# LayerNorm statistics: per-tile aggregation replaced by one batched join on GpSimd, with the norm chain's queueing adjusted

A Trainium2 kernel in Tile, reviewed for correctness before it was run.

## The reference

~~~python
import numpy as np
import jax
import jax.numpy as jnp
def _softmax(x, axis=-1):
    return jax.nn.softmax(x, axis=axis)
def _gelu(x):
    return jax.nn.gelu(x, approximate=True)
def _silu(x):
    return jax.nn.silu(x)
def _sigmoid(x):
    return jax.nn.sigmoid(x)
def _layernorm(x, axis=-1, eps=1e-05):
    m = jnp.mean(x, axis=axis, keepdims=True)
    v = jnp.var(x, axis=axis, keepdims=True)
    return (x - m) / jnp.sqrt(v + eps)
def _scatter_add(tgt, idx, src, axis=0):
    return tgt.at[idx].add(src)
def _segment_sum(src, seg, n):
    return jax.ops.segment_sum(src, seg, n)
kernel_name = 'mk_xattn_seq_d2_seqx_r4_93c8c7'
def setup_inputs(seed: int=0):
    np.random.seed(seed)
    _w = jnp.asarray
    def _rec_inputs():
        import jax
        import jax.numpy as jnp
        _rk = jax.random.key(seed)
        x = -0.0001233 + 1 * jax.random.normal(jax.random.fold_in(_rk, 1), (4, 512, 320), jnp.float32)
        _lenS = 512 - jax.random.randint(jax.random.fold_in(_rk, 7), (4,), 0, max(1, 512 // 4) + 1, jnp.int32)
        _lenS2 = 1601 - jax.random.randint(jax.random.fold_in(_rk, 8), (4,), 0, max(1, 1601 // 4) + 1, jnp.int32)
        _ctx_768P = jax.random.normal(jax.random.fold_in(_rk, 11), (4, 16, 192), jnp.float32)
        _ctx_768c = jax.random.dirichlet(jax.random.fold_in(_rk, 511), 0.3 * jnp.ones((16,), jnp.float32), (4, 1601))
        _ctx_768t = jnp.einsum('bsk,bkd->bsd', _ctx_768c, _ctx_768P)
        _ctx_768t = _ctx_768t * jax.lax.rsqrt(jnp.mean(jnp.square(_ctx_768t)) + 1e-12) * 0.953939
        ctx_768 = 0.00272024 + 0.999456 * (_ctx_768t + 0.3 * jax.random.normal(jax.random.fold_in(_rk, 611), (4, 1601, 192), jnp.float32))
        return (x, ctx_768)
    x, ctx_768 = _rec_inputs()
    def _L0_xattn_setup():
        import jax, jax.numpy as jnp
        import numpy as np
        D = 320
        H = 20
        DH = D // H
        CTX = 192
        FF_IN = 4 * D
        EPS = 1e-05
        def _ln(x, g, b):
            m = jnp.mean(x, axis=-1, keepdims=True)
            v = jnp.mean(jnp.square(x - m), axis=-1, keepdims=True)
            return (x - m) * jax.lax.rsqrt(v + EPS) * g + b
        def _attn(x, ctx, wq, wk, wv, wo, bo, heads):
            b, n, _ = x.shape
            j = ctx.shape[1]
            dh = wq.shape[1] // heads
            scale = dh ** (-0.5)
            q = (x @ wq).reshape(b, n, heads, dh).transpose(0, 2, 1, 3)
            k = (ctx @ wk).reshape(b, j, heads, dh).transpose(0, 2, 1, 3)
            v = (ctx @ wv).reshape(b, j, heads, dh).transpose(0, 2, 1, 3)
            sim = jnp.einsum('bhid,bhjd->bhij', q, k) * scale
            a = jax.nn.softmax(sim, axis=-1)
            out = jnp.einsum('bhij,bhjd->bhid', a, v)
            out = out.transpose(0, 2, 1, 3).reshape(b, n, heads * dh)
            return out @ wo + bo
        key = jax.random.key(seed)
        ks = jax.random.split(key, 24)
        r = lambda k, shp, s: jax.random.normal(k, shp, dtype=jnp.float32) * s
        d = {'x': r(ks[0], (8, 256, D), 1.0), 'context': r(ks[1], (8, 77, CTX), 1.0), 'heads': H, 'n1_g': jnp.ones((D,), jnp.float32), 'n1_b': jnp.zeros((D,), jnp.float32), 'q1': r(ks[2], (D, D), D ** (-0.5)), 'k1': r(ks[3], (D, D), D ** (-0.5)), 'v1': r(ks[4], (D, D), D ** (-0.5)), 'o1_w': r(ks[5], (D, D), D ** (-0.5)), 'o1_b': jnp.zeros((D,), jnp.float32), 'n2_g': jnp.ones((D,), jnp.float32), 'n2_b': jnp.zeros((D,), jnp.float32), 'q2': r(ks[6], (D, D), D ** (-0.5)), 'k2': r(ks[7], (CTX, D), CTX ** (-0.5)), 'v2': r(ks[8], (CTX, D), CTX ** (-0.5)), 'o2_w': r(ks[9], (D, D), D ** (-0.5)), 'o2_b': jnp.zeros((D,), jnp.float32), 'n3_g': jnp.ones((D,), jnp.float32), 'n3_b': jnp.zeros((D,), jnp.float32), 'ff_w1': r(ks[10], (D, 2 * FF_IN), D ** (-0.5)), 'ff_b1': jnp.zeros((2 * FF_IN,), jnp.float32), 'ff_w2': r(ks[11], (FF_IN, D), FF_IN ** (-0.5)), 'ff_b2': jnp.zeros((D,), jnp.float32)}
        return d
    _L0_xattn_all = _L0_xattn_setup()
    _L0_xattn_in = {k: v for k, v in _L0_xattn_all.items() if k in ('n1_g', 'n1_b', 'q1', 'k1', 'v1', 'o1_w', 'o1_b', 'n2_g', 'n2_b', 'q2', 'k2', 'v2', 'o2_w', 'o2_b', 'n3_g', 'n3_b', 'ff_w1', 'ff_b1', 'ff_w2', 'ff_b2')}
    del _L0_xattn_all
    def _L1_xattn_setup():
        import jax, jax.numpy as jnp
        import numpy as np
        D = 320
        H = 20
        DH = D // H
        CTX = 192
        FF_IN = 4 * D
        EPS = 1e-05
        def _ln(x, g, b):
            m = jnp.mean(x, axis=-1, keepdims=True)
            v = jnp.mean(jnp.square(x - m), axis=-1, keepdims=True)
            return (x - m) * jax.lax.rsqrt(v + EPS) * g + b
        def _attn(x, ctx, wq, wk, wv, wo, bo, heads):
            b, n, _ = x.shape
            j = ctx.shape[1]
            dh = wq.shape[1] // heads
            scale = dh ** (-0.5)
            q = (x @ wq).reshape(b, n, heads, dh).transpose(0, 2, 1, 3)
            k = (ctx @ wk).reshape(b, j, heads, dh).transpose(0, 2, 1, 3)
            v = (ctx @ wv).reshape(b, j, heads, dh).transpose(0, 2, 1, 3)
            sim = jnp.einsum('bhid,bhjd->bhij', q, k) * scale
            a = jax.nn.softmax(sim, axis=-1)
            out = jnp.einsum('bhij,bhjd->bhid', a, v)
            out = out.transpose(0, 2, 1, 3).reshape(b, n, heads * dh)
            return out @ wo + bo
        key = jax.random.key(seed)
        ks = jax.random.split(key, 24)
        r = lambda k, shp, s: jax.random.normal(k, shp, dtype=jnp.float32) * s
        d = {'x': r(ks[0], (8, 256, D), 1.0), 'context': r(ks[1], (8, 77, CTX), 1.0), 'heads': H, 'n1_g': jnp.ones((D,), jnp.float32), 'n1_b': jnp.zeros((D,), jnp.float32), 'q1': r(ks[2], (D, D), D ** (-0.5)), 'k1': r(ks[3], (D, D), D ** (-0.5)), 'v1': r(ks[4], (D, D), D ** (-0.5)), 'o1_w': r(ks[5], (D, D), D ** (-0.5)), 'o1_b': jnp.zeros((D,), jnp.float32), 'n2_g': jnp.ones((D,), jnp.float32), 'n2_b': jnp.zeros((D,), jnp.float32), 'q2': r(ks[6], (D, D), D ** (-0.5)), 'k2': r(ks[7], (CTX, D), CTX ** (-0.5)), 'v2': r(ks[8], (CTX, D), CTX ** (-0.5)), 'o2_w': r(ks[9], (D, D), D ** (-0.5)), 'o2_b': jnp.zeros((D,), jnp.float32), 'n3_g': jnp.ones((D,), jnp.float32), 'n3_b': jnp.zeros((D,), jnp.float32), 'ff_w1': r(ks[10], (D, 2 * FF_IN), D ** (-0.5)), 'ff_b1': jnp.zeros((2 * FF_IN,), jnp.float32), 'ff_w2': r(ks[11], (FF_IN, D), FF_IN ** (-0.5)), 'ff_b2': jnp.zeros((D,), jnp.float32)}
        return d
    _L1_xattn_all = _L1_xattn_setup()
    _L1_xattn_in = {k: v for k, v in _L1_xattn_all.items() if k in ('n1_g', 'n1_b', 'q1', 'k1', 'v1', 'o1_w', 'o1_b', 'n2_g', 'n2_b', 'q2', 'k2', 'v2', 'o2_w', 'o2_b', 'n3_g', 'n3_b', 'ff_w1', 'ff_b1', 'ff_w2', 'ff_b2')}
    del _L1_xattn_all
    return {'x': x, 'ctx_768': ctx_768, 'L0_xattn_n1_g': _L0_xattn_in['n1_g'], 'L0_xattn_n1_b': _L0_xattn_in['n1_b'], 'L0_xattn_q1': _L0_xattn_in['q1'], 'L0_xattn_k1': _L0_xattn_in['k1'], 'L0_xattn_v1': _L0_xattn_in['v1'], 'L0_xattn_o1_w': _L0_xattn_in['o1_w'], 'L0_xattn_o1_b': _L0_xattn_in['o1_b'], 'L0_xattn_n2_g': _L0_xattn_in['n2_g'], 'L0_xattn_n2_b': _L0_xattn_in['n2_b'], 'L0_xattn_q2': _L0_xattn_in['q2'], 'L0_xattn_k2': _L0_xattn_in['k2'], 'L0_xattn_v2': _L0_xattn_in['v2'], 'L0_xattn_o2_w': _L0_xattn_in['o2_w'], 'L0_xattn_o2_b': _L0_xattn_in['o2_b'], 'L0_xattn_n3_g': _L0_xattn_in['n3_g'], 'L0_xattn_n3_b': _L0_xattn_in['n3_b'], 'L0_xattn_ff_w1': _L0_xattn_in['ff_w1'], 'L0_xattn_ff_b1': _L0_xattn_in['ff_b1'], 'L0_xattn_ff_w2': _L0_xattn_in['ff_w2'], 'L0_xattn_ff_b2': _L0_xattn_in['ff_b2'], 'L1_xattn_n1_g': _L1_xattn_in['n1_g'], 'L1_xattn_n1_b': _L1_xattn_in['n1_b'], 'L1_xattn_q1': _L1_xattn_in['q1'], 'L1_xattn_k1': _L1_xattn_in['k1'], 'L1_xattn_v1': _L1_xattn_in['v1'], 'L1_xattn_o1_w': _L1_xattn_in['o1_w'], 'L1_xattn_o1_b': _L1_xattn_in['o1_b'], 'L1_xattn_n2_g': _L1_xattn_in['n2_g'], 'L1_xattn_n2_b': _L1_xattn_in['n2_b'], 'L1_xattn_q2': _L1_xattn_in['q2'], 'L1_xattn_k2': _L1_xattn_in['k2'], 'L1_xattn_v2': _L1_xattn_in['v2'], 'L1_xattn_o2_w': _L1_xattn_in['o2_w'], 'L1_xattn_o2_b': _L1_xattn_in['o2_b'], 'L1_xattn_n3_g': _L1_xattn_in['n3_g'], 'L1_xattn_n3_b': _L1_xattn_in['n3_b'], 'L1_xattn_ff_w1': _L1_xattn_in['ff_w1'], 'L1_xattn_ff_b1': _L1_xattn_in['ff_b1'], 'L1_xattn_ff_w2': _L1_xattn_in['ff_w2'], 'L1_xattn_ff_b2': _L1_xattn_in['ff_b2']}
def reference(x, ctx_768, L0_xattn_n1_g, L0_xattn_n1_b, L0_xattn_q1, L0_xattn_k1, L0_xattn_v1, L0_xattn_o1_w, L0_xattn_o1_b, L0_xattn_n2_g, L0_xattn_n2_b, L0_xattn_q2, L0_xattn_k2, L0_xattn_v2, L0_xattn_o2_w, L0_xattn_o2_b, L0_xattn_n3_g, L0_xattn_n3_b, L0_xattn_ff_w1, L0_xattn_ff_b1, L0_xattn_ff_w2, L0_xattn_ff_b2, L1_xattn_n1_g, L1_xattn_n1_b, L1_xattn_q1, L1_xattn_k1, L1_xattn_v1, L1_xattn_o1_w, L1_xattn_o1_b, L1_xattn_n2_g, L1_xattn_n2_b, L1_xattn_q2, L1_xattn_k2, L1_xattn_v2, L1_xattn_o2_w, L1_xattn_o2_b, L1_xattn_n3_g, L1_xattn_n3_b, L1_xattn_ff_w1, L1_xattn_ff_b1, L1_xattn_ff_w2, L1_xattn_ff_b2):
    import jax
    import jax.numpy as jnp
    def _L0_xattn_ref(x, context, heads, n1_g, n1_b, q1, k1, v1, o1_w, o1_b, n2_g, n2_b, q2, k2, v2, o2_w, o2_b, n3_g, n3_b, ff_w1, ff_b1, ff_w2, ff_b2):
        import jax, jax.numpy as jnp
        import numpy as np
        D = 320
        H = 20
        DH = D // H
        CTX = 192
        FF_IN = 4 * D
        EPS = 1e-05
        def _ln(x, g, b):
            m = jnp.mean(x, axis=-1, keepdims=True)
            v = jnp.mean(jnp.square(x - m), axis=-1, keepdims=True)
            return (x - m) * jax.lax.rsqrt(v + EPS) * g + b
        def _attn(x, ctx, wq, wk, wv, wo, bo, heads):
            b, n, _ = x.shape
            j = ctx.shape[1]
            dh = wq.shape[1] // heads
            scale = dh ** (-0.5)
            q = (x @ wq).reshape(b, n, heads, dh).transpose(0, 2, 1, 3)
            k = (ctx @ wk).reshape(b, j, heads, dh).transpose(0, 2, 1, 3)
            v = (ctx @ wv).reshape(b, j, heads, dh).transpose(0, 2, 1, 3)
            sim = jnp.einsum('bhid,bhjd->bhij', q, k) * scale
            a = jax.nn.softmax(sim, axis=-1)
            out = jnp.einsum('bhij,bhjd->bhid', a, v)
            out = out.transpose(0, 2, 1, 3).reshape(b, n, heads * dh)
            return out @ wo + bo
        h1 = _ln(x, n1_g, n1_b)
        x = _attn(h1, h1, q1, k1, v1, o1_w, o1_b, heads) + x
        h2 = _ln(x, n2_g, n2_b)
        x = _attn(h2, context, q2, k2, v2, o2_w, o2_b, heads) + x
        h3 = _ln(x, n3_g, n3_b)
        proj = h3 @ ff_w1 + ff_b1
        a, g = jnp.split(proj, 2, axis=-1)
        ff = a * jax.nn.gelu(g, approximate=False) @ ff_w2 + ff_b2
        return ff + x
    def _L1_xattn_ref(x, context, heads, n1_g, n1_b, q1, k1, v1, o1_w, o1_b, n2_g, n2_b, q2, k2, v2, o2_w, o2_b, n3_g, n3_b, ff_w1, ff_b1, ff_w2, ff_b2):
        import jax, jax.numpy as jnp
        import numpy as np
        D = 320
        H = 20
        DH = D // H
        CTX = 192
        FF_IN = 4 * D
        EPS = 1e-05
        def _ln(x, g, b):
            m = jnp.mean(x, axis=-1, keepdims=True)
            v = jnp.mean(jnp.square(x - m), axis=-1, keepdims=True)
            return (x - m) * jax.lax.rsqrt(v + EPS) * g + b
        def _attn(x, ctx, wq, wk, wv, wo, bo, heads):
            b, n, _ = x.shape
            j = ctx.shape[1]
            dh = wq.shape[1] // heads
            scale = dh ** (-0.5)
            q = (x @ wq).reshape(b, n, heads, dh).transpose(0, 2, 1, 3)
            k = (ctx @ wk).reshape(b, j, heads, dh).transpose(0, 2, 1, 3)
            v = (ctx @ wv).reshape(b, j, heads, dh).transpose(0, 2, 1, 3)
            sim = jnp.einsum('bhid,bhjd->bhij', q, k) * scale
            a = jax.nn.softmax(sim, axis=-1)
            out = jnp.einsum('bhij,bhjd->bhid', a, v)
            out = out.transpose(0, 2, 1, 3).reshape(b, n, heads * dh)
            return out @ wo + bo
        h1 = _ln(x, n1_g, n1_b)
        x = _attn(h1, h1, q1, k1, v1, o1_w, o1_b, heads) + x
        h2 = _ln(x, n2_g, n2_b)
        x = _attn(h2, context, q2, k2, v2, o2_w, o2_b, heads) + x
        h3 = _ln(x, n3_g, n3_b)
        proj = h3 @ ff_w1 + ff_b1
        a, g = jnp.split(proj, 2, axis=-1)
        ff = a * jax.nn.gelu(g, approximate=False) @ ff_w2 + ff_b2
        return ff + x
    x = _L0_xattn_ref(x, ctx_768, 20, L0_xattn_n1_g, L0_xattn_n1_b, L0_xattn_q1, L0_xattn_k1, L0_xattn_v1, L0_xattn_o1_w, L0_xattn_o1_b, L0_xattn_n2_g, L0_xattn_n2_b, L0_xattn_q2, L0_xattn_k2, L0_xattn_v2, L0_xattn_o2_w, L0_xattn_o2_b, L0_xattn_n3_g, L0_xattn_n3_b, L0_xattn_ff_w1, L0_xattn_ff_b1, L0_xattn_ff_w2, L0_xattn_ff_b2)
    x = _L1_xattn_ref(x, ctx_768, 20, L1_xattn_n1_g, L1_xattn_n1_b, L1_xattn_q1, L1_xattn_k1, L1_xattn_v1, L1_xattn_o1_w, L1_xattn_o1_b, L1_xattn_n2_g, L1_xattn_n2_b, L1_xattn_q2, L1_xattn_k2, L1_xattn_v2, L1_xattn_o2_w, L1_xattn_o2_b, L1_xattn_n3_g, L1_xattn_n3_b, L1_xattn_ff_w1, L1_xattn_ff_b1, L1_xattn_ff_w2, L1_xattn_ff_b2)
    return x
_drawn_inputs = setup_inputs
def setup_inputs(seed=0):
    import zlib
    import numpy as np
    out = dict(_drawn_inputs(seed))
    spreads = {'L0_xattn_n1_g': (1.0, 0.2),
     'L0_xattn_n1_b': (0.0, 0.1),
     'L0_xattn_o1_b': (0.0, 0.1),
     'L0_xattn_n2_g': (1.0, 0.2),
     'L0_xattn_n2_b': (0.0, 0.33),
     'L0_xattn_o2_b': (0.0, 0.1),
     'L0_xattn_n3_g': (1.0, 0.2),
     'L0_xattn_n3_b': (0.0, 0.1),
     'L0_xattn_ff_b1': (0.0, 0.1),
     'L0_xattn_ff_b2': (0.0, 0.1),
     'L1_xattn_n1_g': (1.0, 0.2),
     'L1_xattn_n1_b': (0.0, 0.1),
     'L1_xattn_o1_b': (0.0, 0.1),
     'L1_xattn_n2_g': (1.0, 0.6),
     'L1_xattn_n2_b': (0.0, 0.63),
     'L1_xattn_o2_b': (0.0, 0.1),
     'L1_xattn_n3_g': (1.0, 0.2),
     'L1_xattn_n3_b': (0.0, 0.1),
     'L1_xattn_ff_b1': (0.0, 0.1),
     'L1_xattn_ff_b2': (0.0, 0.1)}
    factors = {}
    for name, (base, spread) in spreads.items():
        noise = np.random.default_rng([zlib.crc32(name.encode()), seed]).standard_normal(out[name].shape)
        drawn = base * np.exp(spread * noise) if base else spread * noise
        out[name] = jnp.asarray(drawn.astype(out[name].dtype))
    for name, factor in factors.items():
        out[name] = (out[name] * factor).astype(out[name].dtype)
    return out
~~~

## The kernel before

This version passed the check below.

Parts that the change does not touch are left out, as marked.

~~~python
from collections import deque
from contextlib import ExitStack
import concourse.bass as bass
import concourse.tile as tile
from concourse import mybir
from concourse.masks import make_identity
from concourse._compat import with_exitstack
F32 = mybir.dt.float32
F32R = mybir.dt.float32r
I32 = mybir.dt.int32
AF = mybir.ActivationFunctionType
ALU = mybir.AluOpType
AX = mybir.AxisListType
PSUM = bass.MemoryType.PSUM
B, N, D = 4, 512, 320
S2, CTX = 1601, 192
H, DH = 20, 16
FF = 4 * D
L = 2
EPS = 1e-5
P = 128
NQ = N // P
G, HG = 5, 4
GD = HG * DH
SLOT = 32
GT = GD // SLOT
VW = DH + 1
NC2 = (S2 + P - 1) // P
DK = [(0, 0, 112), (1, 112, 112), (2, 224, 96)]
CK = [(0, 0, 96), (1, 96, 96)]
KB = CTX // 32
QT = (NC2 - 1) * 32
TAIL = S2 - 4 * QT
PIECE = (QT + 32) // 4
NHC = FF // P
AHEAD = 8
PARTS = [(0, 2 * HG), (2 * HG, H)]
FK = [(0, 0, P), (1, P, P)]
REST = D - 2 * P
NAMES = (
    "n1_g n1_b q1 k1 v1 o1_w o1_b n2_g n2_b q2 k2 v2 o2_w o2_b n3_g n3_b ff_w1 ff_b1 ff_w2 ff_b2"
).split()
class Pace:
# ... lines 44 to 63 left out
    def see(self, r):
# ... lines 65 to 75 left out
        if kind == "InstMatmult":
            (b,) = banks
            mode = tuple(i.tile_size or (P, P))
            if mode != self.mode:
                self.at["PE"] = max([self.at["PE"], *self.tiles.values()]) + 0.25
                self.tiles, self.mode = {}, mode
            pos = tuple(i.tile_position or (0, 0))
            self.at["PE"] = max(self.at["PE"], self.opens.get(b, 0.0) + 0.1)
            one = i.ins[0].dtype == F32R
# ... lines 85 to 106 left out
def kernel_body(ctx: ExitStack, tc: tile.TileContext, x, context, ws, out):
    nc = tc.nc
    dma = nc.sync.dma_start
    const = ctx.enter_context(tc.tile_pool(name="const", bufs=1))
    wpool = ctx.enter_context(tc.tile_pool(name="weights", bufs=1))
    one = ctx.enter_context(tc.tile_pool(name="one", bufs=1))
    two = ctx.enter_context(tc.tile_pool(name="two", bufs=2))
    three = ctx.enter_context(tc.tile_pool(name="three", bufs=3))
    dram = ctx.enter_context(tc.tile_pool(name="dram", bufs=1, space=bass.MemoryType.DRAM))
    ps = ctx.enter_context(tc.tile_pool(name="ps", bufs=1, space=PSUM))
    pace_of = Pace()
    see = pace_of.see
    def bank(name, shape=(P, 512)):
        i = pace_of.first()
        t = ps.tile(list(shape), F32, tag=f"bank{i}", name=name)
# ... lines 122 to 124 left out
    ident = const.tile([P, P], F32, name="ident")
    make_identity(nc, ident)
    mvs = [const.tile([P, 6, 2], F32, name=f"mv{i}") for i in range(2)]
    for mv in mvs:
        nc.gpsimd.memset(mv[:, NQ:], 1.0)
    columns_of = const.tile([P, NC2 * H * VW + SLOT - VW], F32, name="vals")
    nc.gpsimd.memset(columns_of, 1.0)
    vals = columns_of[:, : NC2 * H * VW].rearrange("p (c h w) -> p c h w", h=H, w=VW)
    nmax = [const.tile([P, (HG + 1) * NQ], F32, name=f"nmax{i}") for i in range(2)]
    for nm in nmax:
        nc.gpsimd.memset(nm[:, HG * NQ :], 0.0)
    kbuf = [const.tile([P, 4 * QT + P], F32, name=f"kT{i}") for i in range(4)]
    qbuf = [const.tile([P, 2, 2, N // 2], F32, name=f"q{i}") for i in range(5)]
    mrows = [const.tile([P, N], F32, name=f"m{i}") for i in range(2)]
    for m in mrows:
        nc.gpsimd.memset(m, 0.0)
    units_of = const.tile([P, P], F32, name="units")
    nc.gpsimd.memset(units_of, 1.0)
    fill = qbuf[3][:, 0].rearrange("p e n -> p (e n)")
    see(nc.vector.memset(fill, 1.0))
    W3 = 3 * 112
    xrows = [const.tile([P, NQ * D + W3 - D], F32, name=f"x{b}") for b in range(B)]
    for xr in xrows:
        nc.gpsimd.memset(xr[:, NQ * D :], 0.0)
    xs = [xr[:, : NQ * D].rearrange("p (t d) -> p t d", d=D) for xr in xrows]
    loaded = {}
    def load_x(b):
        src = x[b].rearrange("(c p) d -> p c d", p=P)
        def part(t):
            dma(out=xs[b][:, t], in_=src[:, t])
            loaded[b] = clock["round"] if t == NQ - 1 else 1 << 30
        return [lambda t=t: part(t) for t in range(NQ)]
    wself = wpool.tile([P, 9 * D], F32, name="wself")
    wq1, wk1, wv1 = (wself[:, i * 3 * D : (i + 1) * 3 * D].rearrange("p (k d) -> p k d", d=D) for i in range(3))
    wo = wpool.tile([P, 3, D], F32, name="wo")
    w1 = wpool.tile([P, 2, 2 * FF], F32, name="w1")
# ... lines 161 to 165 left out
    w1r = wpool.tile([P, FF], F32, name="w1r")
    w2 = wpool.tile([P, NHC, D], F32, name="w2")
# ... lines 168 to 175 left out
    own = const.tile([P, 7, N], F32, name="pr")
# ... lines 177 to 186 left out
    b1 = wpool.tile([P, 2 * NHC], F32, name="b1")
    brow = [wpool.tile([P, D], F32, name=f"brow{i}") for i in range(2)]
    lng = [wpool.tile([P, 3], F32, name=f"lng{i}") for i in range(3)]
    lnb = [wpool.tile([P, 3], F32, name=f"lnb{i}") for i in range(3)]
# ... lines 191 to 196 left out
    def load_columns(t, v, chunks):
        with nc.allow_non_contiguous_dma(reason="a vector's elements go to partitions"):
            for k, at, n in chunks:
                dma(out=t[:n, k : k + 1], in_=v[at : at + n].rearrange("(p o) -> p o", o=1))
# ... lines 201 to 228 left out
    def load_ff(l):
        def small():
            load_norm(l, 2)
            with nc.allow_non_contiguous_dma(reason="a vector's elements go to partitions"):
                dma(out=b1, in_=ws[l]["ff_b1"].rearrange("(c p) -> p c", p=P))
        return [small]
# ... lines 235 to 251 left out
    class Unit:
        def __init__(self, l, kind, b, g):
# ... lines 254 to 266 left out
            self.valued = 0
            self.steps = 2 * self.nch if kind != "ff" else 2 * NHC + NQ
            self.before = self.other = None
            self.early = False
# ... lines 271 to 286 left out
    for i, u in enumerate(attn):
# ... lines 288 to 294 left out
        else:
            part = u.m % 4 if u.m < B * G - 1 else 0
            u.kT, u.k0 = (kbuf[0], part * N) if part < 3 else (kbuf[2], 0)
            u.other = attn[i - 3] if u.m == B * G - 1 else attn[i - 4] if u.m > 3 or u.m == 3 and u.l else None
        u.qbuf = qbuf[4 if u.early else i % 4]
        u.mrow = mrows[i % 2]
    chains = {n: deque() for n in ("divide", "over", "project", "slots", "norm", "context", "early", "proj", "values")}
    clock = {"round": 0, "credit": 0.0, "lights": 0, "slots": 0, "tiles": None, "beside": True}
    ALIKE = ("project", "early", "proj", "values")
    LIGHT = 0.01
    stage = [0] * B
    start = {"on": True}
    def step_bank(shape, name):
        return bank(name, shape)
    def warm(n):
# ... lines 310 to 312 left out
        pace_of.unread(ps)
    def yes():
        return True
    def add(chain, cost, f, due, ready=yes, soon=yes):
        chains[chain].append((cost if isinstance(cost, tuple) else (cost,), due, ready, soon, f))
    def late_by(n):
        if clock["tiles"] is None or sum(chains[n][0][0]) < 0.1:
            return 0
        return 0 if (n in ALIKE) == clock["tiles"] else 3
    def pick(heavy=True):
        heads = [
            (q[0][1] + late_by(n), n)
            for n, q in chains.items()
            if q and (heavy or sum(q[0][0]) < 0.1) and q[0][2]() and q[0][3]() and (q[0][0][0] != LIGHT or clock["lights"] > 0 and (clock["beside"] or q[0][1] <= clock["round"] + 0))
        ]
        return min(heads)[1] if heads else None
# ... lines 329 to 333 left out
    def pace():
        todo = []
        for q in chains.values():
            due = 1 << 30
            for costs, d, *_ in reversed(q):
                due = min(due, d)
                todo.append((due, sum(costs)))
        most = total = 0.0
        for due, cost in sorted(todo):
            total += cost
            most = max(most, total / max(1, due - clock["round"]))
        return most
    def next_cost():
# ... lines 347 to 367 left out
                    if beside is not None:
                        break
                    heavy = False
                    continue
                done += 1
                clock["beside"] = True
                if clock["tiles"] is not None:
                    clock["tiles"] = name in ALIKE
            run(name)
            if cost == LIGHT:
                clock["lights"] -= 1
            clock["slots"] -= name == "slots"
        clock["tiles"] = None
        clock["beside"] = True
    def until(test, name):
        while not test():
            assert chains[name], name
            run(name)
    def guess_root(var):
        a, h, y = (two.tile([P, 3, 3], F32, tag=f"root{i}", name=f"root{i}")[:, :, :2] for i in range(3))
        z = two.tile([P, 6], F32, tag="root3", name="root3").rearrange("p (a b) -> p a b", b=2)
        see(nc.vector.tensor_scalar(a, var, EPS, None, ALU.add))
        see(nc.vector.tensor_scalar(
            z.bitcast(I32), a.bitcast(I32), 1, None, ALU.logical_shift_right
        ))
        see(nc.vector.tensor_scalar(y.bitcast(I32), z.bitcast(I32), -1, 0x5F3759DF, ALU.mult, ALU.add))
        eng = nc.vector if start["on"] else nc.gpsimd
        eng.tensor_scalar(h, a, -0.5, None, ALU.mult)
        return h, y, z
    def better_root(h, y, z):
        eng = nc.vector if start["on"] else nc.gpsimd
        eng.tensor_tensor(z, y, y, ALU.mult)
        eng.tensor_tensor(z, z, h, ALU.mult)
        if start["on"]:
            eng.scalar_tensor_tensor(y, z, 1.5, y, ALU.add, ALU.mult)
            return
        eng.tensor_scalar(z, z, 1.5, None, ALU.add)
        eng.tensor_tensor(y, y, z, ALU.mult)
    hn_used = []
    readers = []
    def may_overwrite():
        return len(readers) < 2 or readers[-2]()
    def add_norm(l, b, i, put, done, due):
        xb = xs[b]
        s = {}
        def stats(t):
            if t == 0:
                hn_used.append(b)
                mvs.reverse()
                s["mv"] = mvs[0]
            st = three.tile([P, 6], F32, tag="st6", name="st6")
            see(nc.vector.bn_stats(st, xb[:, t, :]))
            see(nc.vector.bn_aggr(s["mv"][:, t, :], st))
        def root(step):
            if step == 0:
                s["root"] = guess_root(s["mv"][:, :, 1])
                s["rstd"] = [s["root"][1][:, t // 2, t % 2 : t % 2 + 1] for t in range(NQ)]
            for _ in range(step + 1):
                better_root(*s["root"])
            s["round"] = clock["round"]
        def normalise(t):
            if t == 0:
                s["hn"] = one.tile([P, NQ, D + REST], F32, tag="hn", name="hn")
                s["apart"] = i < 2 and not start["on"]
            if i < 2 and not start["on"]:
                apart = s["hn"][:, t, : 3 * (W3 // 3 + 1)].rearrange("p (k n) -> p k n", k=3)[:, :, : W3 // 3]
                see(nc.vector.tensor_scalar(
                    apart, xrows[b][:, t * D : t * D + W3],
                    s["mv"][:, t, 0:1], s["rstd"][t], ALU.subtract, ALU.mult,
                ))
                s["round"] = clock["round"]
                return
            for to, at, n in ((0, 0, D), (D, D - REST, REST))[: 1 + i // 2]:
                see(nc.vector.tensor_scalar(
                    s["hn"][:, t, to : to + n], xb[:, t, at : at + n],
                    s["mv"][:, t, 0:1], s["rstd"][t], ALU.subtract, ALU.mult,
                ))
            s["round"] = clock["round"]
        def turn(k, at, n):
            if k == 0:
                s["hT"] = two.tile([P, 3, N], F32, tag="hT", name="hT")
                readers.append(done)
            ps = step_bank([P, N], "hps")
            n += REST if n == REST else 0
            for t in range(NQ):
                to = at + (k if s["apart"] else 0)
                see(nc.tensor.transpose(ps[:n, t * P : (t + 1) * P], s["hn"][:, t, to : to + n], ident))
            if start["on"] and k == 1:
                see(nc.vector.tensor_scalar(
                    s["hT"][:n, k, :], ps[:n, :],
                    lng[i][:n, k : k + 1], lnb[i][:n, k : k + 1], ALU.mult, ALU.add,
                ))
            else:
                see(nc.scalar.activation(
                    s["hT"][:n, k, :], ps[:n, :], AF.Identity,
                    bias=lnb[i][:n, k : k + 1], scale=lng[i][:n, k : k + 1],
                ))
            for t in () if start["on"] else ((0,), (1,), (2, 3))[k]:
                nc.gpsimd.tensor_tensor(xb[:, t, :], xb[:, t, :], brow[(3 * l + i) % 2], ALU.add)
            if k == 2:
                hn_used.pop()
                put(s["hT"])
        for t in range(NQ):
            add(
                "norm", LIGHT, lambda t=t: stats(t), due - 28 + t,
                (lambda: stage[b] == 3 * l + i and not hn_used and b in loaded) if t == 0 else yes,
                (lambda: b == 0 or clock["round"] >= loaded[b] + 5) if t == 0 else yes,
            )
        for step in range(2):
            add(
                "norm", 0.0 if step else LIGHT, lambda step=step: root(step), due - 24 + step, yes,
                (lambda: clock["round"] > s["round"]) if step else yes,
            )
        for t in range(NQ):
            add(
                "norm", LIGHT, lambda t=t: normalise(t), due - 19 + t, yes,
                (lambda: clock["round"] >= s["round"] + 1) if t == 0 else yes,
            )
        for k, at, n in (DK if i < 2 else FK + [(2, 2 * P, REST)]):
            add(
                "norm", 0.58, lambda k=k, at=at, n=n: turn(k, at, n), due - 6 + 2 * k,
                may_overwrite if k == 0 else yes, lambda: clock["round"] >= s["round"] + 1,
            )
    CGRP = [(c0, min(2, NC2 - c0)) for c0 in range(0, NC2, 2)]
    ctx_in = {}
    def load_context(b, i):
        c0, n = CGRP[i]
        t = ctx_room[i % 2]
        rows = min(S2, (c0 + n) * P) - c0 * P
        full = rows // P
        if full:
            dma(
                out=t[:, :full, :],
                in_=context[b, c0 * P : (c0 + full) * P, :].rearrange("(c p) d -> p c d", p=P),
            )
        if rows % P:
            see(nc.vector.memset(t[rows % P // SLOT * SLOT :, full, :], 0.0))
            dma(out=t[: rows % P, full, :], in_=context[b, (c0 + full) * P : S2, :])
        ctx_in[b, i] = t, clock["round"]
    saved = [dram.tile([P, KB, QT + 32], F32, name=f"ctxT{b}") for b in range(B)]
    saved_tail = [dram.tile([CK[0][2], 2, TAIL], F32, name=f"tail{b}") for b in range(B)]
    outs_of = [dram.tile([G, P, N], F32, name=f"outs{b}") for b in range(B)]
    one_over = [dram.tile([H, N], F32, name=f"over{b}") for b in range(B)]
    def add_context(l, b, put, due, free):
        s = {}
        def tiles():
            s["cT"] = one.tile([P, KB, QT + 32], F32, tag="ctxT", name="ctxT")
            s["tail"] = one.tile([CK[0][2], 2, TAIL], F32, tag="tail", name="tail")
        def later(n):
            return lambda: clock["round"] >= s["round"] + n
        def load(k):
            if k == 0:
                tiles()
                dma(out=s["tail"], in_=saved_tail[b])
            dma(out=s["cT"][:, k : k + 2, :], in_=saved[b][:, k : k + 2, :])
            s["round"] = clock["round"]
        def save(k):
            dma(out=saved[b][:, k, :], in_=s["cT"][:, k, :])
            s["round"] = clock["round"]
        if l:
            for k in range(0, KB, 2):
                add("context", 0.0, lambda k=k: load(k), due - 14 + k, free if k == 0 else yes, later(2) if k else yes)
            add("context", 0.0, lambda: put(s), due - 2, yes, later(4))
            return
        def turn(i):
# ... lines 533 to 536 left out
            for c in range(n):
                at = (c0 + c) * 32
                see(nc.vector.transpose(s["cT"][:, :, at : at + 32], t[:, c, :]))
            if i + 2 < len(CGRP):
                load_context(b, i + 2)
# ... lines 542 to 551 left out
        for i in range(len(CGRP)):
            add(
                "context", LIGHT, lambda i=i: turn(i), due - 2 * (len(CGRP) - i), free if i == 0 else yes,
                lambda i=i: clock["round"] >= ctx_in[b, i][1] + 4,
            )
        add("context", 0.3, tail, due)
        add("context", 0.0, lambda: dma(out=saved_tail[b], in_=s["tail"]), due, yes, later(2))
        for k in range(KB):
            add("context", 0.0, lambda k=k: save(k), due, yes, later(2))
    def lead(u):
        if u.i == 0:
# ... lines 563 to 567 left out
    def split(x, high):
        eng = nc.vector if start["on"] else nc.gpsimd
        eng.tensor_scalar(high.bitcast(F32R), x, 1.0, None, ALU.mult)
        eng.tensor_tensor(x, x, high, ALU.subtract)
    def rows_of(t, s):
        return t.rearrange("(r s) n -> s r n", s=2)[s]
# ... lines 574 to 576 left out
    def room(kind):
        n = asked[kind] - 2
        return n < 0 or len(sent[kind]) > n and clock["round"] >= sent[kind][n] + 3
    def empty(kind, left):
        while len(groups[kind]) > left:
# ... lines 582 to 584 left out
    def stages(kind="stage"):
        empty(kind, 1)
        asked[kind] += 1
        if kind == "kstage":
            kstage.reverse()
            return kstage[0]
        if start["on"]:
            t = mine[6 - asked[kind]].rearrange("p (e n) -> p e n", e=2)
        else:
            t = two.tile([P, 2, N // 2], F32, tag="stage", name="stage")
        return [t[:, e] for e in range(2)] + [t]
    def slots_soon(us, fs, name, kind="stage"):
        fs = list(fs)
        done = fs.pop()
        def last():
            done()
            sent[kind].append(clock["round"])
            for u in us:
                setattr(u, name, -9 if start["on"] else clock["round"])
        group = deque(fs + [last])
        groups[kind].append(group)
        for u in us:
            u.slots.append(group)
        if start["on"]:
            empty(kind, 0)
        for _ in tuple(group):
            add("slots", 0.0, lambda: group and group.popleft()(), clock["round"] + 3, yes, ready_at(clock["round"] + 2))
    def ready_at(r):
        return lambda: clock["slots"] > 0 and clock["round"] >= r
    def add_proj(u):
        wq, wk = wq2 if u.cross else wq1, wk1
        chain = "early" if u.early else "proj"
        due = lead(u) - (6 if u.cross else 10)
        keys_due, apart = (
            (units[u.i - 4].start, 8) if u.early else (lead(u) - 5, 3) if u.m == 1 else (due - 10, 4)
        ) if u.cross else (due, 0)
        tiles = [
            (
# ... lines 623 to 630 left out
        if u.g == 0:
            last = units[u.before.i - u.before.g] if u.before else None
            def free():
                return last is None or last.made["kv" if last.cross else "k"] == G and last.vmade[1] == last.nch
            if u.cross and not u.early:
                add_context(u.l, u.b, lambda s: u.own.update(kv=s["cT"], tail=s["tail"]), keys_due - 3 * apart - 2, free)
            def hold_context():
                until(lambda: "kv" in u.own, "context")
                u.kvT = u.own["kv"]
            def hold():
                until(lambda: "h" in u.own, "norm")
                u.hT = u.own["h"]
                if not u.cross:
                    u.kvT = u.own["h"]
            if u.cross:
                add(chain, 0.0, hold_context, keys_due - 3 * apart - 2, yes, lambda: "kv" in u.own)
            else:
                add(chain, 0.0, hold, due - 4, yes, lambda: "h" in u.own)
        parts = 2 if u.cross else 1
        made = {}
        def queries(part):
# ... lines 652 to 671 left out
            def move(i):
                queue = (nc.sync, nc.scalar)[i] if start["on"] else nc.sync
                rows = both[i * GD : (i + 1) * GD].rearrange("r e (o n) -> r o (e n)", o=1)
                queue.dma_start(
# ... lines 676 to 681 left out
        def keys():
# ... lines 683 to 696 left out
            def move(i):
                queue = (nc.sync, nc.scalar)[i] if start["on"] else nc.sync
                queue.dma_start(
                    out=u.kT[:, u.k0 + i * w : u.k0 + (i + 1) * w],
# ... lines 701 to 705 left out
        mates = [v for v in units[u.i : u.i + 2] if v.cross and v.b == u.b]
        alone = u.m < 2 or u.g == G - 1
        mates = [u] if alone else mates if u.g % 2 == 0 else []
        pieces = (
# ... lines 710 to 712 left out
        def keys_of_context(i):
# ... lines 714 to 728 left out
            for a, ps in enumerate(pss):
                see((nc.vector.tensor_copy if a % 2 else nc.scalar.copy)(low[:, a, :], ps[:, :PIECE]))
            split(low, high)
            def move(v, at, where, tail):
# ... lines 733 to 750 left out
        def unread():
            return u.n < 4 or u.early or attn[u.n - 4].scored == attn[u.n - 4].nch
        def free():
            return all(v.other is None or v.other.scored == v.other.nch for v in mates or [u])
        def add_queries():
            if u.g == 0 and u.cross:
                add(chain, 0.0, hold, due - 4, yes, lambda: "h" in u.own)
            for part in range(parts):
                add(chain, (0.05 + 0.427 / parts,) * 3, lambda part=part: queries(part), units[u.i - 4].start if u.early else due - 2, unread)
        if not u.cross:
            if u.i:
                add_queries()
            add(chain, (0.477,) * 3, keys, due, free)
            if not u.i:
                add_queries()
        else:
            for i in range(len(pieces) if mates else 0):
                after = (3 - i) * apart if len(pieces) == 4 else (1 - i) * 2 * apart
                add(chain, 1.1, lambda i=i: keys_of_context(i), keys_due - after, free, lambda: room("kstage"))
            add_queries()
    def add_values(u):
# ... lines 772 to 791 left out
        def values_of_context(i, s):
# ... lines 793 to 805 left out
            for a, ps in enumerate(pss):
                see((nc.vector.tensor_copy if a % 2 else nc.scalar.copy)(
                    vals[:, 4 * s + a, h0:h1, 0:DH], ps[:, :w].rearrange("p (h d) -> p h d", d=DH)
                ))
            u.vmade[i] += 4
        for i, g in enumerate((0, 2)):
            user = attn[u.n - (4, 1)[i]] if u.n else None
            w = (PARTS[i][1] - PARTS[i][0]) * DH
            def free(c, user=user):
                return u.kvT is not None and (user is None or user.valued > min(c, user.nch - 1))
            for s in range((NC2 - 1) // 4 if u.cross else 0):
                add(
# ... lines 818 to 825 left out
    def max_pairs(u):
# ... lines 827 to 829 left out
        u.nmax = nmax[u.n % 2]
        u.nm = u.nmax[:, : HG * NQ]
        u.pm = two.tile([P, NQ, HG, ns], F32, tag="pm", name="pm") if ns > 1 else None
        def passes(heads, outs, t, keys):
# ... lines 834 to 844 left out
        def full_two(heads, t, s):
            pss = [bank("sps") for _ in heads]
            if ns == 1:
                to = u.nm.rearrange("p (j t) -> p j t", t=NQ)[:, :, t]
            else:
                to = u.pm[:, t, :, s]
            def reduce():
                for j, ps in zip(heads, pss):
                    see(nc.vector.tensor_reduce(to[:, j : j + 1], ps, AX.X, ALU.max, negate=(ns == 1)))
            keys = slice(u.k0 + s * 512, u.k0 + (s + 1) * 512)
            return passes(heads, pss, t, keys), reduce
        def rest_two(heads):
            w = rest + rest % 2
            pss = [bank("sps") for _ in heads]
            todo = [
                f
                for t in range(NQ)
                for f in passes(
                    heads, [ps[:, t * w : (t + 1) * w] for ps in pss], t, slice(u.nkeys - w, u.nkeys),
                )
            ]
            def reduce():
                for j, ps in zip(heads, pss):
                    see(nc.vector.tensor_reduce(
                        u.pm[:, :, j, full], ps[:, : NQ * w].rearrange("p (t w) -> p t w", w=w), AX.X, ALU.max
                    ))
            return todo, reduce
        pairs = [
            deque([lambda heads=heads, t=t, s=s: full_two(heads, t, s)] for s in range(full) for t in range(NQ))
            for heads in ((2, 3), (0, 1))
        ]
# ... lines 876 to 879 left out
    def max_reduce(u):
        if u.pm is not None:
            see(nc.vector.tensor_reduce(
                u.nm.rearrange("p (j t) -> p t j", t=NQ), u.pm, AX.X, ALU.max, negate=True
            ))
    def max_end(u):
        room = two.tile([P, SLOT + 2 * NQ], F32, tag="nm2", name="nm2")
        both = room[:, :SLOT]
        turned = two.tile([P, SLOT], F32, tag="turned", name="turned")
        high, low = (both.rearrange("p (j e t) -> p e j t", j=HG, e=2)[:, e] for e in range(2))
        nm = u.nm.rearrange("p (j t) -> p j t", t=NQ)
        apart = room.rearrange("p (j e t) -> p e j t", j=HG + 1, e=2)[:, 0]
        see(nc.vector.tensor_scalar(apart.bitcast(F32R), u.nmax, 1.0, None, ALU.mult))
        see(nc.vector.tensor_tensor(low, nm, high, ALU.subtract))
        see(nc.vector.transpose(turned, both))
        to = u.mrow.rearrange("(n s) (t i r) -> s i n t r", s=DH, t=NQ, r=SLOT)[0]
        for i in range(P // SLOT):
            queue = (nc.sync, nc.scalar)[i % 2] if start["on"] else nc.sync
            queue.dma_start(out=to[i], in_=turned[i * SLOT : (i + 1) * SLOT, :])
    def add_finish(u):
# ... lines 900 to 904 left out
        def divide():
            s = {"round": clock["round"]}
            room = one.tile([P, N], F32, tag="oturn", name="oturn")
            w = N // 4
            rows = outs_of[u.b].rearrange("g (j s) n -> (g j) s n", s=SLOT)
            def then(n, f, cost=0.0, ready=yes):
                def g():
                    f()
                    s["round"] = clock["round"]
                add("over", cost, g, now - 20, ready, lambda: clock["round"] >= s["round"] + n)
            def load(k, at, n):
                if k == 0:
                    held["open"] += 1
                    s["aT"] = one.tile([P, 3, N], F32, tag="aT", name="aT")
                dma(out=s["aT"][:n, k, :], in_=rows[at // DH : (at + n) // DH, :DH, :])
            def times(k, n):
                nc.gpsimd.tensor_tensor(s["aT"][:n, k, :], s["aT"][:n, k, :], room[:n], ALU.mult)
            def spread(k, at, n):
                dma(
# ... lines 924 to 930 left out
            for k, at, n in DK:
                then(1, lambda k=k, at=at, n=n: load(k, at, n), 0.0, (lambda: not held["open"]) if k == 0 else yes)
                if k == 0:
                    then(2, lambda: see(nc.vector.reciprocal(room[: 4 * H, :w], room[: 4 * H, :w])), LIGHT)
                    then(1, lambda: dma(out=each, in_=room[: 4 * H, :w]))
            for k, at, n in DK:
# ... lines 937 to 939 left out
        def project(aT, t, part):
            cols = slice(part * D // 2, (part + 1) * D // 2)
            ps = step_bank([P, 512], "ops")
            for k, at, n in DK:
                for f, m in tiles_of(P):
# ... lines 945 to 950 left out
                    ))
            see(nc.vector.tensor_tensor(xs[u.b][:, t, cols], ps[:, : D // 2], xs[u.b][:, t, cols], ALU.add))
        def end(aT):
            now = clock["round"]
            for t in range(NQ):
                for part in range(2):
                    add(
                        "project", (0.317,) * 3, lambda t=t, part=part: project(aT, t, part),
                        now + 6 + u.nch * t + u.nch // 2 * part, yes, lambda: clock["round"] >= now + 3,
                    )
            add("project", 0.0, done, now + 6 + u.nch * NQ)
        def done():
            held["open"] -= 1
            after(u)
        add("divide", 0.0, turn, now - 20, yes, lambda: clock["round"] >= now + 3)
    late = []
    def flush():
# ... lines 968 to 982 left out
    def main(u, give, nxt):
# ... lines 984 to 986 left out
        def score(c, j):
            r = min(P, u.nkeys - c * P)
            rows = slice(j * SLOT, (j + 1) * SLOT)
            st = bank("st")
            keys = u.kT[rows, u.k0 + u.cols[c] : u.k0 + u.cols[c] + r].bitcast(F32R)
            def product(e):
                see(nc.tensor.matmul(st[:r, :], lhsT=keys, rhs=u.q[rows, :, e].bitcast(F32R), start=(e == 0), stop=False))
            def less_maximum():
                see(nc.tensor.matmul(
                    st[:r, :],
                    lhsT=units_of[rows, :r].bitcast(F32R),
                    rhs=u.mrow[rows, :].bitcast(F32R),
# ... lines 999 to 1001 left out
            def exponential():
                p = place()
                see(nc.scalar.activation(p[:r], st[:r], AF.Exp))
                pr[c, j] = p
            return [lambda: product(0), lambda: product(1), less_maximum], exponential
        last = nxt is None or nxt.kind == "ff"
        def values(c):
            if u.g in (0, 2):
# ... lines 1010 to 1022 left out
            if c == 0:
                u.o = three.tile([P, N], F32, tag="o", name="o")
                see((nc.vector.tensor_copy if last else nc.scalar.copy)(u.o, ps))
            elif last:
                see(nc.vector.tensor_tensor(u.o, ps, u.o, ALU.add))
            else:
                vo = place()
                see(nc.scalar.copy(vo, ps))
                nc.gpsimd.tensor_tensor(u.o, u.o, vo, ALU.add)
            if u.valued == u.nch:
                add_finish(u)
        for c in range(u.nch):
# ... lines 1035 to 1049 left out
            late.append(lambda c=c: values(c))
            steps(None, 1 if extra or c == u.nch - 1 else 3)
            for i, e in enumerate(extra[1:]):
                if i and next_cost() is not None:
# ... lines 1054 to 1062 left out
    def add_norms(i):
        while norms and norms[0].i <= i + (1 if norms[0].kind == "ff" else AHEAD + 1 if norms[0].early else 6):
# ... lines 1065 to 1067 left out
            else:
                def done(u=u):
                    return u.made["q"] == G and (u.cross or u.made["k"] == G and u.vmade[1] == u.nch)
                due = lead(u) - 10
                add_norm(u.l, u.b, int(u.cross), lambda t, u=u: u.own.update(h=t), done, due)
    def ff_main(u, give, nxt):
        done = 0
# ... lines 1075 to 1086 left out
        hc = one.tile([P, 5, N], F32, tag="ctxT", name="hid")
# ... lines 1088 to 1109 left out
        def gate(c, pss):
            gl = mine[5 + c % 2]
            see(nc.scalar.activation(gl, pss[1], AF.Gelu, bias=b1[:, NHC + c : NHC + c + 1]))
            if c >= len(hid):
                hid.append(mine[c - 5])
            see(nc.vector.scalar_tensor_tensor(hid[c], pss[0], b1[:, c : c + 1], gl, ALU.add, ALU.mult))
        def banks():
            return [[bank("fps"), bank("fps")] for e in range(2)]
        pss = None
        for c in range(0, NHC, 2):
# ... lines 1120 to 1123 left out
            for e in range(2):
                if e or ahead:
                    beside(ahead and not e, 2)
                full(c + e, pss[e], not ahead)
# ... lines 1128 to 1135 left out
        ff_read.append(u)
        for t in range(NQ):
            ps = bank("yps")
            for c in range(NHC):
# ... lines 1140 to 1145 left out
                ))
            see(nc.vector.tensor_tensor(xs[u.b][:, t, :], ps[:, :D], xs[u.b][:, t, :], ALU.add))
            if u.l == L - 1:
                dma(out=out[u.b, t * P : (t + 1) * P, :], in_=xs[u.b][:, t, :])
            beside(True, 1)
        after(u)
    EARLY = 7
    def before(u):
        if u.kind == "cross" and u.g == 1 and u.b + 1 < B or u.kind == "self" and u.m == EARLY - 2:
            b = u.b + 1 if u.cross else 0
            if u.l == 0:
# ... lines 1157 to 1162 left out
        if u.kind == "self" and u.m == EARLY:
            add_context(u.l, 0, lambda s: units[u.i - u.m + B * G].own.update(kv=s["cT"], tail=s["tail"]), u.start + 36, yes)
    def after(u):
        stage[u.b] += 1
# ... lines 1167 to 1178 left out
    def at_hand(v):
        return not (v.qwhen is None or v.kwhen is None) and clock["round"] >= max(v.qwhen, v.kwhen) + 3
    def at_once(v):
        chain = "early" if v.early else "proj"
# ... lines 1183 to 1186 left out
    def giver(u):
        ahead, coming = [], []
        for v in units[u.i + 1 : u.i + AHEAD + 1]:
            if v.kind == "ff":
                break
            coming.append(v)
            if v.i <= u.i + 2 and (v.i == u.i + 1 or u.kind != "ff" or units[u.i + 1].kind == "self") or v.early:
                ahead.append(v)
                if v.pairs is None:
# ... lines 1196 to 1198 left out
        def give(h, alone=False):
# ... lines 1200 to 1206 left out
            for v in coming:
# ... lines 1208 to 1212 left out
                if rest > 0:
                    most = max(most, (total - rest * (not alone)) / (2 * rest))
                if left(v) and (rest == 1 or alone and rest < 1):
                    urgent = urgent or v
                    owed = max(owed, 1.0 if alone and rest > -4 else (left(v) + 1) // 2)
            owed += most * went if total else 0.0
# ... lines 1219 to 1261 left out
    for fs in (load_out(0, "o1_w"), load_x(3), load_cross(0), load_ff(0)):
        loads.extend(fs)
    start["on"] = False
    run("proj")
    for _ in range(4):
        run("values")
    for t in range(NQ):
        nc.gpsimd.tensor_tensor(xs[0][:, t, :], xs[0][:, t, :], brow[0], ALU.add)
    clock["credit"] = 0.0
    for i, u in enumerate(units):
        nxt = units[i + 1] if i + 1 < len(units) else None
        before(u)
        if u.kind == "ff":
            flush()
            now(loads)
            loads.clear()
            until(lambda: u.hT is not None, "norm")
        add_norms(i)
        for k in (3, AHEAD):
# ... lines 1281 to 1286 left out
_INS = ["x", "ctx_768"] + [f"L{l}_xattn_{n}" for l in range(L) for n in NAMES]
def kernel(**inputs):
# ... lines 1289 to 1295 left out
    for name in _INS:
        a = _np.ascontiguousarray(inputs[name])
        arrays[f"in_{name}_dram"] = a
        args[name] = nc.dram_tensor(
            f"in_{name}_dram", a.shape, _mybir.dt.from_np(a.dtype), kind="ExternalInput"
        ).ap()
    y = nc.dram_tensor("out_0_dram", (B, N, D), F32, kind="ExternalOutput").ap()
# ... lines 1303 to 1308 left out
~~~

## The change

After the start-up phase, each norm keeps its four `bn_stats` records in one `st24` tile. A new `join` step combines the records of all four row tiles on GpSimd, replacing four small `bn_aggr` instructions on VectorE. It forms the mean from the two half means. It forms the variance from the two half sums of squares plus a quarter of the squared mean difference. The start-up norm keeps the old path, and the square root waits a round so that VectorE does not stall on GpSimd.

~~~diff
--- before.py
+++ after.py
@@ -414,11 +414,29 @@
             if t == 0:
                 hn_used.append(b)
                 mvs.reverse()
                 s["mv"] = mvs[0]
-            st = three.tile([P, 6], F32, tag="st6", name="st6")
-            see(nc.vector.bn_stats(st, xb[:, t, :]))
-            see(nc.vector.bn_aggr(s["mv"][:, t, :], st))
+            if start["on"]:
+                st = three.tile([P, 6], F32, tag="st6", name="st6")
+                see(nc.vector.bn_stats(st, xb[:, t, :]))
+                see(nc.vector.bn_aggr(s["mv"][:, t, :], st))
+                return
+            if t == 0:
+                s["st"] = two.tile([P, NQ, 6], F32, tag="st24", name="st24")
+            see(nc.vector.bn_stats(s["st"][:, t, :], xb[:, t, :]))
+        def join():
+            st, mv = s["st"], s["mv"]
+            apart = two.tile([P, NQ], F32, tag="apart", name="apart")
+            mean, var = mv[:, :NQ, 0], mv[:, :NQ, 1]
+            nc.gpsimd.tensor_tensor(apart, st[:, :, 1], st[:, :, 4], ALU.subtract)
+            nc.gpsimd.tensor_tensor(mean, st[:, :, 1], st[:, :, 4], ALU.add)
+            nc.gpsimd.tensor_tensor(var, st[:, :, 2], st[:, :, 5], ALU.add)
+            nc.gpsimd.tensor_tensor(apart, apart, apart, ALU.mult)
+            nc.gpsimd.tensor_scalar(mean, mean, 0.5, None, ALU.mult)
+            nc.gpsimd.tensor_scalar(apart, apart, 0.25, None, ALU.mult)
+            nc.gpsimd.tensor_scalar(var, var, 1.0 / D, None, ALU.mult)
+            nc.gpsimd.tensor_tensor(var, var, apart, ALU.add)
+            s["round"] = clock["round"]
         def root(step):
             if step == 0:
                 s["root"] = guess_root(s["mv"][:, :, 1])
                 s["rstd"] = [s["root"][1][:, t // 2, t % 2 : t % 2 + 1] for t in range(NQ)]
@@ -472,12 +490,14 @@
                 "norm", LIGHT, lambda t=t: stats(t), due - 28 + t,
                 (lambda: stage[b] == 3 * l + i and not hn_used and b in loaded) if t == 0 else yes,
                 (lambda: b == 0 or clock["round"] >= loaded[b] + 5) if t == 0 else yes,
             )
+        if not start["on"]:
+            add("norm", 0.0, join, due - 24)
         for step in range(2):
             add(
                 "norm", 0.0 if step else LIGHT, lambda step=step: root(step), due - 24 + step, yes,
-                (lambda: clock["round"] > s["round"]) if step else yes,
+                (lambda: clock["round"] > s["round"]) if step or not start["on"] else yes,
             )
         for t in range(NQ):
             add(
                 "norm", LIGHT, lambda t=t: normalise(t), due - 19 + t, yes,
~~~

## The check

The check is the build for the chip, then a run in the instruction-level simulator with its race detector on. The run must end, and the outputs must be finite and agree with the reference within bounds. The ways it can end:

A. it passes
B. a data race: two accesses to the same memory (SBUF, PSUM or DRAM) that nothing orders, a PSUM bank conflict among them
C. a semaphore race: a wait that different increments can meet, or an increment or clear that is not ordered with a wait and can change what the wait sees
D. deadlock or hang: instructions wait on each other for ever, whether the build finds the cycle, the simulator stops, or the run times out
E. NaN or inf turns up in an output or on the way
F. wrong values: finite, but they differ from the reference by more than the check allows
G. a read of memory that was never written or still holds another tile's data, or an access out of bounds
H. the build refuses the kernel: no space, an operand or instruction that the hardware rules do not allow, or a check of the builder such as low-precision accumulation
I. the chip stops the program with an error

## The review, before the run

**Phase consistency (least trusted).** `stats` tests `start["on"]` when it runs. `if not start["on"]: add("norm", 0.0, join, due - 24)` tests it when the norm is queued. A norm queued during start-up but run afterwards would fill `st24` and never get a `join`. `guess_root` would then read `mv[:, :NQ, 1]`, which only the start-up path or `join` writes; the early memset covers `mv[:, NQ:]` alone.

The second norm would be the victim. `mvs.reverse()` hands it the other `mv`, which has never been written apart from that memset. `add_norms(i)` takes units up to `i + 6`, and batch 1's first self unit appears to be unit 5, so `add_norms(0)` called before `start["on"] = False` would trigger this. The start-up block is not shown. The main loop itself calls `add_norms(0)` after start-up, so batch 1 is covered there unless it was queued earlier. The explicit queue-time guards, on both `join` and the root's wait, suggest that only the first norm is queued in start-up. The doubt stays open.

The opposite mix, queued after start-up but run during it, cannot occur, because the flag only falls. The first norm must finish in start-up, since the code right after it runs `proj` and `values` on its result.

**Chain order.** `norm` is a deque run from its head: four `stats`, `join`, two `root`, four `normalise`, then the turns. `join` sets `s["round"]` before the new condition on root step 0 reads it. `until` runs heads without testing the `soon` conditions, and the order still holds. A cost of 0.0 was already used for root step 1.

**Formula.** `join` treats each record as (count, mean, sum of squared deviations) for two equal halves. D = 320 gives 160 elements per half.
- The mean is (m1 + m4)·0.5.
- The variance is (s2 + s5)/320 + 0.25·(m1 − m4)².

That is the exact merge of two halves of 160. `apart` is taken before `mean` is written and squared before it is scaled. All of it is fp32, and the squared difference of half means brings no harmful cancellation. If fields 2 and 5 were plain variances, the result would be wrong by a factor near 160. The division by D shows the author means sums.

**Shapes and initialisation.** `st[:, :, 1]`, `mean`, `var` and `apart` are all [128, 4]. All 24 columns of `st24` are written by four `bn_stats` calls before `join`. `guess_root` still reads six variances, four from `join` and two from the memset.

**Ordering across engines.**
- VectorE writes `st24`, GpSimd reads it and writes `mv`, and VectorE reads `mv` in `guess_root` and `normalise`. All are tracked tile accesses, so the waits are generated.
- Reuse of `mv` two norms later is an ordinary tracked write-after-read.
- The GpSimd steps depend on one another, but each core touches only its own 16 partitions throughout. The Trainium skill's GPSIMD Engine Reference warns about reading partitions that another core wrote, and that does not arise here.
- GpSimd touches no PSUM; every operand of `join` is in SBUF.

**Slots and deadlock.** `st24` and `apart` have two slots each. `hn_used` admits one norm at a time, so a slot's last reader belongs to a `join` two norms back. No cycle forms. Round timings shift by about one, which may move bank choices made by `Pace`, but no dependency is reversed.

**Space.** The new tiles add 2·(96 + 16) = 224 bytes per partition, 256 with 32-byte padding. `st6` remains for start-up. The visible tiles sum to about 211.0 KB. The Trainium skill's SBUF page gives about 208 KiB usable, or 212,992 bytes. That leaves roughly 2 KB before any hidden tile: tight, but probably enough.

**Instruction forms.** GpSimd `tensor_tensor` and immediate `tensor_scalar` in fp32 are already used by `better_root` after start-up. Strided inputs and in-place outputs follow the same forms.

Chances: A 0.67, B 0.01, C 0.01, D 0.03, E 0.05, F 0.03, G 0.14, H 0.05, I 0.01.

Forecast: A

## The result

The version read memory that it had not written, or went out of bounds.

~~~text
RuntimeError: Attempt to read data for sbuf tensor mv0_82 (id: 7) accessed memory that's partially uninitialized
~~~

## The repair

A later version passed the same check. Against the failing version:

~~~diff
--- before.py
+++ after.py
@@ -409,27 +409,32 @@
         return len(readers) < 2 or readers[-2]()
     def add_norm(l, b, i, put, done, due):
         xb = xs[b]
         s = {}
         def stats(t):
             if t == 0:
                 hn_used.append(b)
                 mvs.reverse()
                 s["mv"] = mvs[0]
-            if start["on"]:
+            if t == 0:
+                s["plain"] = start["on"]
+            if s["plain"]:
                 st = three.tile([P, 6], F32, tag="st6", name="st6")
                 see(nc.vector.bn_stats(st, xb[:, t, :]))
                 see(nc.vector.bn_aggr(s["mv"][:, t, :], st))
                 return
             if t == 0:
                 s["st"] = two.tile([P, NQ, 6], F32, tag="st24", name="st24")
             see(nc.vector.bn_stats(s["st"][:, t, :], xb[:, t, :]))
         def join():
+            s["round"] = -1
+            if s["plain"]:
+                return
             st, mv = s["st"], s["mv"]
             apart = two.tile([P, NQ], F32, tag="apart", name="apart")
             mean, var = mv[:, :NQ, 0], mv[:, :NQ, 1]
             nc.gpsimd.tensor_tensor(apart, st[:, :, 1], st[:, :, 4], ALU.subtract)
             nc.gpsimd.tensor_tensor(mean, st[:, :, 1], st[:, :, 4], ALU.add)
             nc.gpsimd.tensor_tensor(var, st[:, :, 2], st[:, :, 5], ALU.add)
             nc.gpsimd.tensor_tensor(apart, apart, apart, ALU.mult)
             nc.gpsimd.tensor_scalar(mean, mean, 0.5, None, ALU.mult)
             nc.gpsimd.tensor_scalar(apart, apart, 0.25, None, ALU.mult)
@@ -485,24 +490,23 @@
             if k == 2:
                 hn_used.pop()
                 put(s["hT"])
         for t in range(NQ):
             add(
                 "norm", LIGHT, lambda t=t: stats(t), due - 28 + t,
                 (lambda: stage[b] == 3 * l + i and not hn_used and b in loaded) if t == 0 else yes,
                 (lambda: b == 0 or clock["round"] >= loaded[b] + 5) if t == 0 else yes,
             )
-        if not start["on"]:
-            add("norm", 0.0, join, due - 24)
+        add("norm", 0.0, join, due - 24)
         for step in range(2):
             add(
                 "norm", 0.0 if step else LIGHT, lambda step=step: root(step), due - 24 + step, yes,
-                (lambda: clock["round"] > s["round"]) if step or not start["on"] else yes,
+                lambda: clock["round"] > s["round"],
             )
         for t in range(NQ):
             add(
                 "norm", LIGHT, lambda t=t: normalise(t), due - 19 + t, yes,
                 (lambda: clock["round"] >= s["round"] + 1) if t == 0 else yes,
             )
         for k, at, n in (DK if i < 2 else FK + [(2, 2 * P, REST)]):
             add(
                 "norm", 0.58, lambda k=k, at=at, n=n: turn(k, at, n), due - 6 + 2 * k,
~~~

## Which parts matter

Each of these was run through the same check:

- only the part of the repair at lines 418 to 418 (from `if start["on"]:`) of the failing version: read memory that it had not written, or went out of bounds, as before
- the repair without its part at lines 499 to 499 (from `(lambda: clock["round"] > s["round"]) if step or not start["on"] else `) of the failing version: passed the check

## Why

The version makes one decision in two places and at two times. `stats` reads `start["on"]` when a queued step runs. `if not start["on"]:` before `add("norm", 0.0, join, due - 24)` reads it when the norm is queued. A norm queued while the flag is on, but run after it falls, gets the new statistics without the step that turns them into mean and variance.

The tool names the buffer, and the code says whose it is. `mvs` starts as mv0, mv1, and each norm calls `mvs.reverse()` and takes `mvs[0]`. The first norm therefore takes mv1 and the second takes mv0. The only earlier write to mv0 in the printed code is `nc.gpsimd.memset(mv[:, NQ:], 1.0)`, which covers entries 4 and 5 of six.

The order of events is as follows:
- The second norm is queued while `start["on"]` is true, so its chain holds no `join`.
- The flag falls.
- Its four `stats` steps run, fill `st24` and never touch mv0.
- `root(0)` calls `guess_root(s["mv"][:, :, 1])`, whose first instruction reads six variances per partition. Two come from the memset and four were never written.

That is the "partially uninitialized" read of mv0. The message names no instruction, but this is the first read of `mv` in the chain.

Other mixtures do not fit. Had all four `stats` run with the flag on, `bn_aggr` would have written mv0. Had the flag fallen between them, `s["st"]` would not exist, since it is made only at `t == 0`, and the build would have stopped on a missing key. Had the norm been queued with the flag off, `join` would stand ahead of `root` in the deque.

The part runs agree. Fixing the choice once per norm in `s["plain"]` (line 418) leaves the failure as before, so the flag did not change among the `stats` steps. The gap lies between queueing and running.

The essential line of the repair is the unconditional `add("norm", 0.0, join, due - 24)`. Once `join` is always queued, it must do nothing for a norm that took the `bn_aggr` path. Hence `if s["plain"]: return`, which needs the latch. Without that return, the start-up norm's `join` would look up `s["st"]`, which it never made. That is by reading; neither part was run alone. Together they cure the fault: every norm's mean and variance now have a writer, chosen where its statistics are made.

The changed wait on `root` (line 499) has no part in it, because the repair without it passed. It asks the first `root` step of a norm queued in start-up to wait for a round later than the one `join` records. `s["round"] = -1` appears to serve that wait, giving a plain norm a value to compare; not run by itself.

The evidence does not settle which start-up call queued the second norm, nor whether others were queued with it.

## On a chip

Yes: nothing writes entries 0 to 3 of mv0 before `guess_root` and `normalise` read them, so a chip would use whatever bytes lay in SBUF as mean and variance. That norm's output would be wrong, probably with no error raised. This rests on the code; no chip run is shown.

## The review in hindsight

The review named the cause exactly, down to "The second norm would be the victim" and the memset covering only `mv[:, NQ:]`, but it gave G 0.14 and forecast A.

The step that went wrong is: "The explicit queue-time guards, on both `join` and the root's wait, suggest that only the first norm is queued in start-up." That takes the changed line as evidence for the assumption the line depends on.

The printed code leaned the other way. The review itself says the first norm must finish in start-up, so it must also be queued there. The only visible caller of `add_norm` is `add_norms`, whose window `i + 6` reaches unit 5 for any `i` from -1 up. The review had identified unit 5 as batch 1's first self unit. A call that queues the first norm would thus very likely queue the second. The call itself stands in lines left out, so certainty was not available, but the odds should have been reversed.

Nothing shown contradicts the rest. The repaired version passes with the same `join` arithmetic, which supports its checks of the formula, shapes, chain order and space.

## What to carry to other kernels

When a change splits work into deferred steps, list every read of a mode flag and mark whether it happens at queueing or at running. A producer and the step that finishes its result must take the same decision, made once and stored with the work item; here, storing it for the producer alone was not enough while the finishing step was still queued by the flag. For work that spans the switch, check that every buffer it reads still has a writer, and start with buffers on their first use, since a partial memset does not cover the rest.
